# A change to a kernel

A Trainium2 kernel in Tile for eight cores. Each change is traced through the code before it is run; then its result is given, and at the end why.

## The inputs

From the reference program:

~~~python
kernel_name = 'mk_seq_postln_d1_jaxref_r8_28d2cb'
~~~

The reference program's inputs, by name, type and shape, before any split over the cores:

~~~text
L0_attn_x: bfloat16 [4, 1024, 128]
L0_attn_W_Q: bfloat16 [128, 128]
L0_attn_W_K: bfloat16 [128, 128]
L0_attn_W_V: bfloat16 [128, 128]
L0_attn_W_O: bfloat16 [128, 128]
L0_ffn_Wg: bfloat16 [128, 8]
L0_ffn_bg: bfloat16 [8]
L0_ffn_W1: bfloat16 [8, 128, 512]
L0_ffn_b1: bfloat16 [8, 512]
L0_ffn_W2: bfloat16 [8, 512, 128]
L0_ffn_b2: bfloat16 [8, 128]
~~~

## The kernel

This version passes the check below.

~~~python
import numpy as np
from contextlib import ExitStack
from concourse import bass, mybir
from concourse.masks import make_identity
BF = mybir.dt.bfloat16
F32 = mybir.dt.float32
A = mybir.AluOpType
F = mybir.ActivationFunctionType
AX = mybir.AxisListType
B, S, D, H, DK, E, HID = 4, 1024, 128, 16, 8, 8, 512
NQ = 512
SC = 1.0 / float(np.sqrt(8.0))
def input_shard_spec():
    return {"L0_attn_x": (("core_a", "core_b"), None, None)}
def _bf16(a):
    import ml_dtypes
    return np.ascontiguousarray(a.astype(np.float32)).astype(ml_dtypes.bfloat16)
def _tables():
    theta = 1.0 / 10000.0 ** (np.arange(0, DK, 2, dtype=np.float32) / DK)
    ang = np.arange(S, dtype=np.float32)[None, :] * theta.astype(np.float32)[:, None]
    cos, sin = np.cos(ang), np.sin(ang)
    cos8 = np.concatenate([cos, cos], 0)
    sin8 = np.concatenate([-sin, sin], 0)
    ktab = np.tile(np.concatenate([cos8, cos8, sin8, sin8], 0), (4, 1))
    qfull = np.tile(np.concatenate([cos8, sin8, cos8, sin8], 0), (4, 1))
    per = np.zeros((2, 128, NQ + 64), np.float32)
    rowid = np.zeros((2, 128, 4), np.float32)
    for p in range(2):
        q = np.arange(NQ)
        rows = 2 * q + p
        per[p, :, :256] = qfull[:, rows[:256]]
        per[p, :, 256:320] = rows[None, :64] >= np.arange(128)[:, None]
        per[p, :, 320:] = qfull[:, rows[256:]]
        rowid[p] = rows.reshape(4, 128).T
    return _bf16(ktab), _bf16(per), rowid
class K:
    pass
def kernel(tc, ins, outs):
    nc = tc.nc
    x = ins["L0_attn_x"]
    out = outs[0]
    ktab_np, per_np, rowid_np = _tables()
    ktab_d = nc.inline_tensor(ktab_np, name="ktab")
    per_d = nc.inline_tensor(per_np, name="pertab")
    rowid_d = nc.inline_tensor(rowid_np, name="rowidtab")
    st = ExitStack()
    with st:
        cp = st.enter_context(tc.sbuf_pool(name="const", bufs=1))
        wp = st.enter_context(tc.sbuf_pool(name="work", bufs=3))
        pa = st.enter_context(tc.psum_pool(name="pacc", bufs=2))
        pp = st.enter_context(tc.psum_pool(name="ps", bufs=3))
        cache = {}
        def acc_tile(shape, dt, name):
            return pa.tile(shape, dt, name=name, tag="acc")
        def ct(shape, dt, name):
            if name not in cache:
                cache[name] = cp.tile(shape, dt, name=name)
            return cache[name]
        ET = mybir.EngineType
        pro = ExitStack()
        pro.enter_context(tc.manual_schedule(engines={ET.PE, ET.DVE, ET.Activation, ET.Pool, ET.SP}))
        ident = cp.tile([128, 128], BF, name="ident")
        make_identity(nc, ident[:])
        zt = cp.tile([128, 2], BF, name="zt")
        nc.vector.memset(zt[:], 0.0)
        zp = acc_tile([2, 2], F32, "zp")
        nc.tensor.matmul(zp[:], lhsT=zt[:], rhs=zt[:], start=True, stop=True)
        par_pe = nc.tensor.partition_id() % 2
        nc.tensor.matmul(zp[:], lhsT=zt[:], rhs=zt[:], start=True, stop=True)
        wqk = cp.tile([128, 2, D], BF, name="wqk")
        xT = cp.tile([128, S], BF, name="xT")
        ktab = cp.tile([128, S], BF, name="ktabs")
        per = cp.tile([128, NQ + 64], BF, name="per")
        wvT = cp.tile([128, 128], BF, name="wvT")
        woT = cp.tile([128, 128], BF, name="woT")
        nc.scalar.dma_start(wqk[:, 0, :], ins["L0_attn_W_Q"][:, :])
        nc.scalar.dma_start(wqk[:, 1, :], ins["L0_attn_W_K"][:, :])
        xk = cp.tile([128, 8, D], BF, name="xk")
        xkv = x[0].rearrange("(t s) d -> s t d", s=128)
        nc.sync.dma_start(xk[:, 0:4, :], xkv[:, 0:4, :])
        pid = nc.sync.partition_id()
        par = pid % 2
        nc.sync.dma_start(per[:, 0:320], per_d[bass.ds(par, 1), :, 0:320].rearrange("o a b -> (o a) b"))
        nc.scalar.dma_start(ktab[:, 0:512], ktab_d[:, 0:512])
        wv = cp.tile([128, D], BF, name="wv")
        nc.sync.dma_start(wv[:], ins["L0_attn_W_V"][:, :])
        nc.sync.dma_start(xk[:, 4:8, :], xkv[:, 4:8, :])
        nc.sync.dma_start(ktab[:, 512:1024], ktab_d[:, 512:1024])
        nc.sync.dma_start(per[:, 320:576], per_d[bass.ds(par, 1), :, 320:576].rearrange("o a b -> (o a) b"))
        wo = cp.tile([128, D], BF, name="wo")
        nc.sync.dma_start(wo[:], ins["L0_attn_W_O"][:, :])
        xq = cp.tile([128, 2, 2, D], BF, name="xq")
        xv = x[0].rearrange("(c k p) d -> p k c d", c=4, p=2)
        nc.sync.dma_start(xq[:].rearrange("k h m d -> k (h m) d"), xv[bass.ds(par, 1)].rearrange("o k h f -> (o k) h f"))
        rowid = cp.tile([128, 4], F32, name="rowid")
        nc.sync.dma_start(rowid[:], rowid_d[bass.ds(par, 1)].rearrange("o a b -> (o a) b"))
        wg = cp.tile([128, E], BF, name="wg")
        nc.sync.dma_start(wg[:], ins["L0_ffn_Wg"][:, :])
        wgr0 = cp.tile([128, E], BF, name="wgr0")
        nc.sync.dma_start(wgr0[:], ins["L0_ffn_Wg"][0:1, :].rearrange("a b -> (a b)").partition_broadcast(128))
        b2 = cp.tile([E, D], BF, name="b2")
        nc.sync.dma_start(b2[:], ins["L0_ffn_b2"][:, :])
        w1 = cp.tile([128, E, HID], BF, name="w1")
        nc.sync.dma_start(w1[:], ins["L0_ffn_W1"][:, :, :].rearrange("e f h -> f e h"))
        w1r0 = cp.tile([128, E, HID], BF, name="w1r0")
        nc.sync.dma_start(w1r0[:], ins["L0_ffn_W1"][:, 0, :].partition_broadcast(128))
        w2 = cp.tile([128, E, 4, D], BF, name="w2")
        nc.sync.dma_start(w2[:], ins["L0_ffn_W2"][:, :, :].rearrange("e (c h) f -> h e c f", h=128))
        pq = cp.tile([128, H, 2, 2, 8], BF, name="pq")
        pk = cp.tile([128, H, 2, 2, 8], BF, name="pk")
        idv = ident[:].rearrange("d (h e) -> d h e", e=8)
        def build_perm(eng, a, b):
            for r in range(2):
                eng.tensor_copy(pq[:, a:b, r, 0, :], idv[:, a:b])
                eng.tensor_copy(pq[:, a:b, r, 1, 0:4], idv[:, a:b, 4:8])
                eng.tensor_copy(pq[:, a:b, r, 1, 4:8], idv[:, a:b, 0:4])
            for r in range(2):
                eng.tensor_copy(pk[:, a:b, 0, r, :], idv[:, a:b])
                eng.tensor_copy(pk[:, a:b, 1, r, 0:4], idv[:, a:b, 4:8])
                eng.tensor_copy(pk[:, a:b, 1, r, 4:8], idv[:, a:b, 0:4])
        build_perm(nc.gpsimd, 8, 16)
        va = cp.tile([128, 8, H, 32], BF, name="va")
        nc.gpsimd.memset(va[:, 0:4], 1.0)
        nc.gpsimd.memset(va[:, 4:8], 1.0)
        onec = cp.tile([128, 1], BF, name="onec")
        nc.gpsimd.memset(onec[:], 1.0)
        mhalf = cp.tile([128, 2], F32, name="mhalf")
        nc.gpsimd.memset(mhalf[:], -0.5)
        iot = cp.tile([128, 2, E], F32, name="iot")
        nc.gpsimd.iota(iot[:], pattern=[[0, 2], [1, E]], base=0, channel_multiplier=0, allow_small_or_imprecise_dtypes=True)
        mask = per[:, 256:320]
        x1h, x1l = [], []
        for part in range(2):
            th = cp.tile([128, 2, 128], BF, name=f"x1h{part}")
            nc.gpsimd.memset(th[:, :, 0:1], 1.0)
            tl = cp.tile([128, 2, 128], BF, name=f"x1l{part}")
            nc.gpsimd.memset(tl[:, :, 0:1], 0.0)
            x1h.append(th)
            x1l.append(tl)
        wgd = cp.tile([128, E], F32, name="wgd")
        wgh = cp.tile([128, E], BF, name="wgh")
        wgl = cp.tile([128, E], BF, name="wgl")
        nc.gpsimd.tensor_tensor(wgd[:], wg[:], wgr0[:], op=A.subtract)
        nc.gpsimd.tensor_copy(wgh[:], wgd[:])
        nc.gpsimd.tensor_tensor(wgl[:], wgd[:], wgh[:], op=A.subtract)
        nc.gpsimd.dma_start(wgh[0:1], ins["L0_ffn_bg"][:][None, :])
        wqp0 = cp.tile([128, 2, 128], BF, name="wqp0")
        wqpr = cp.tile([128, 2, 384], BF, name="wqpr")
        q2 = cp.tile([128, 4, NQ], BF, name="q2")
        k2 = cp.tile([128, 4, S], BF, name="k2")
        xTq = xT[:].rearrange("d (k p) -> d k p", p=2)
        def pad_mm(ps, a, b):
            for i, pm in enumerate((pq, pk)):
                nc.tensor.matmul(ps[:, i, 0:32 * (b - a)], lhsT=wqk[:, i, :], rhs=pm[:, a:b].rearrange("d h a b e -> d (h a b e)"), start=True, stop=True)
        def xtrans(h):
            ps = acc_tile([128, 4, 128], BF, "xT_ps")
            for t in range(4):
                nc.tensor.transpose(ps[:, t, :], xk[:, 4 * h + t, :], ident[:])
            nc.vector.tensor_copy(xT[:, h * 512:(h + 1) * 512], ps[:].rearrange("d t s -> d (t s)"))
        def wtrans(dst, src, copy):
            ps = acc_tile([128, 128], BF, "wt_ps")
            nc.tensor.transpose(ps[:], src[:], ident[:])
            copy(dst[:], ps[:])
        def wpad(i, g):
            return wqp0[:, i, :] if g == 0 else wqpr[:, i, (g - 1) * 128:g * 128]
        def project_big(g, h):
            ps = pp.tile([128, 2, 512], F32, name="pj", tag="sc", offset=0)
            nc.tensor.matmul(ps[:, 0, 0:256].rearrange("p (k o) -> p k o", o=1), lhsT=wpad(0, g),
                             rhs=xTq[:, 256 * h:256 * h + 256, bass.ds(par_pe, 1)],
                             start=True, stop=True)
            nc.tensor.matmul(ps[:, 1, :], lhsT=wpad(1, g), rhs=xT[:, h * 512:(h + 1) * 512], start=True, stop=True)
            nc.vector.tensor_tensor(q2[:, g, h * 256:(h + 1) * 256], ps[:, 0, 0:256], per[:, h * 320:h * 320 + 256], op=A.mult)
            nc.vector.tensor_tensor(k2[:, g, h * 512:(h + 1) * 512], ps[:, 1, :], ktab[:, h * 512:(h + 1) * 512], op=A.mult)
        def project_k(g, h):
            pk_ = acc_tile([128, 512], F32, "pjk")
            nc.tensor.matmul(pk_[:], lhsT=wpad(1, g), rhs=xT[:, h * 512:(h + 1) * 512], start=True, stop=True)
            nc.vector.tensor_tensor(k2[:, g, h * 512:(h + 1) * 512], pk_[:], ktab[:, h * 512:(h + 1) * 512], op=A.mult)
        def project_q(gs, h):
            n = len(gs)
            pq_ = acc_tile([128, n, 256], F32, "pjq")
            for i, g in enumerate(gs):
                nc.tensor.matmul(pq_[:, i, :].rearrange("p (k o) -> p k o", o=1), lhsT=wpad(0, g),
                                 rhs=xTq[:, 256 * h:256 * h + 256, bass.ds(par_pe, 1)],
                                 start=True, stop=True)
            nc.vector.tensor_tensor(q2[:, gs[0]:gs[0] + n, h * 256:(h + 1) * 256], pq_[:],
                                    per[:, h * 320:h * 320 + 256].unsqueeze(1).broadcast_to([128, n, 256]), op=A.mult)
        def vproj(h, copy):
            ps = acc_tile([128, 4, 128], F32, "pv")
            for t in range(4):
                tt = 4 * h + t
                nc.tensor.matmul(ps[:, t, :], lhsT=xT[:, tt * 128:(tt + 1) * 128], rhs=wvT[:], start=True, stop=True)
            copy(va[:, 4 * h:4 * h + 4, :, 0:8], ps[:].rearrange("s t (h e) -> s t h e", e=8))
        o = cp.tile([128, 4, 128], BF, name="o")
        rz = cp.tile([128, 2, 2, H], F32, name="rz")
        class Acc:
            def __init__(self, part, gp):
                self.t = None
                self.part = part
                self.gp = gp
                self.first = [True] * 4
            def pv(self, rhs, t, g, j, q0, n):
                if self.t is None:
                    self.t = acc_tile([128, 2, 256], F32, f"acc{self.part}{self.gp}")
                nc.tensor.matmul(self.t[32 * j:32 * j + 32, g - 2 * self.gp, q0:q0 + n], lhsT=va[:, t, 4 * g + j, :], rhs=rhs,
                                 start=self.first[j], stop=True, skip_group_check=True)
                self.first[j] = False
            def normalize(self):
                part, gp = self.part, self.gp
                ob = wp.tile([128, 2, 256], BF, name="ob", bufs=2)
                nc.vector.tensor_copy(ob[:], self.t[:])
                yield
                tp_ = acc_tile([128, 2, 2, 4, 32], BF, "ob_ps")
                for c in range(2):
                    for gg in range(2):
                        nc.tensor.transpose(tp_[:, c, gg].rearrange("q j e -> q (j e)"), ob[:, gg, c * 128:(c + 1) * 128], ident[:])
                yield
                rv = rz[:, part, :, 8 * gp:8 * gp + 8]
                tv = tp_[:].rearrange("q c g j e -> q c (g j) e")
                nc.vector.reciprocal(rv, tv[:, :, :, 8])
                nc.vector.tensor_tensor(o[:, 2 * part:2 * part + 2, 64 * gp:64 * gp + 64].rearrange("p c (j e) -> p c j e", e=8),
                                        tv[:, :, :, 0:8], rv.unsqueeze(3).broadcast_to([128, 2, 8, 8]), op=A.mult)
        ahead = []
        def take():
            if not ahead:
                ahead.append([pp.tile([128, 2, 512], F32, name="sc", tag="sc", offset=0) for _ in range(2)])
            return ahead.pop()
        def warm(n):
            if not ahead:
                ahead.append([pp.tile([128, 2, 512], F32, name="sc", tag="sc", offset=0) for _ in range(2)])
            while n > 0:
                nc.tensor.matmul(ahead[0][0][:, 0, 0:min(n, 512)], lhsT=ident[:], rhs=xT[:, 0:min(n, 512)], start=True, stop=True)
                n -= 512
        def pair(acc, g, pieces, masked):
            base = 256 * acc.part
            sc = take()
            for (t, co, qo, n) in pieces:
                for j in range(4):
                    nc.tensor.matmul(sc[j // 2][:, j % 2, co:co + n],
                                     lhsT=k2[32 * j:32 * j + 32, g, t * 128:(t + 1) * 128],
                                     rhs=q2[32 * j:32 * j + 32, g, qo:qo + n],
                                     start=True, stop=True)
            pts, ms = [], []
            for jp in range(2):
                pt = wp.tile([128, 2, 512], BF, name="pt", bufs=10)
                nc.scalar.activation(pt[:], sc[jp][:], F.Exp, scale=SC)
                def msk(pt=pt):
                    v = pt[:].rearrange("p j (a b) -> p j a b", b=128)[:, :, 0:4:3, 0:64]
                    mv = mask.rearrange("p (a b c) -> p a b c", a=1, b=1).broadcast_to([128, 2, 2, 64])
                    nc.vector.tensor_tensor(v, v, mv, op=A.mult)
                pts.append(pt)
                if masked:
                    ms.append(msk)
            def fin():
                for (t, co, qo, n) in pieces:
                    for j in range(4):
                        acc.pv(pts[j // 2][:, j % 2, co:co + n], t, g, j, qo - base, n)
            return ms, fin
        def odd_pair(acc, gp):
            part = acc.part
            sc = take()
            for gg in range(2):
                for i in range(2):
                    t = 4 * part + 2 * i + 1
                    for j in range(4):
                        nc.tensor.matmul(sc[j // 2][:, j % 2, gg * 128 + 64 * i:gg * 128 + 64 * i + 64],
                                         lhsT=k2[32 * j:32 * j + 32, 2 * gp + gg, t * 128:(t + 1) * 128],
                                         rhs=q2[32 * j:32 * j + 32, 2 * gp + gg, 64 * t:64 * t + 64],
                                         start=True, stop=True)
            pts, ms = [], []
            for jp in range(2):
                pt = wp.tile([128, 2, 4, 64], BF, name="pto", bufs=4)
                nc.scalar.activation(pt[:], sc[jp][:, :, 0:256].rearrange("p j (i c) -> p j i c", i=4), F.Exp, scale=SC)
                def msk(pt=pt):
                    mv = mask.rearrange("p (a b c) -> p a b c", a=1, b=1).broadcast_to([128, 2, 4, 64])
                    nc.vector.tensor_tensor(pt[:], pt[:], mv, op=A.mult)
                pts.append(pt)
                ms.append(msk)
            def fin():
                for gg in range(2):
                    for i in range(2):
                        t = 4 * part + 2 * i + 1
                        for j in range(4):
                            acc.pv(pts[j // 2][:, j % 2, 2 * gg + i, :], t, 2 * gp + gg, j, 64 * t - 256 * part, 64)
            return ms, fin
        UA = [(0, 0, 0, 256), (1, 256, 128, 128), (2, 384, 128, 128)]
        UB = [[(0, 0, 256, 256), (1, 256, 256, 256)],
              [(2, 0, 256, 256), (3, 256, 256, 256)],
              [(4, 0, 256, 256), (5, 256, 384, 128), (6, 384, 384, 128)]]
        pvs_ = []
        def step(res):
            ms, f = res
            pvs_.append((ms, f))
        def drain(n):
            while len(pvs_) > n:
                ms, f = pvs_.pop(0)
                f()
        def emit_masks():
            for ms, _ in pvs_:
                while ms:
                    ms.pop(0)()
        def run(gen, n=99):
            for _ in range(n):
                if next(gen, StopIteration) is StopIteration:
                    break
        accs = {(p, gp): Acc(p, gp) for p in range(2) for gp in range(2)}
        def prep_w1():
            nc.gpsimd.tensor_tensor(w1[:], w1[:], w1r0[:], op=A.subtract)
            nc.gpsimd.dma_start(w1[0:1], ins["L0_ffn_b1"][:, :][None, :, :])
        def big_mm(g, h):
            ps = pp.tile([128, 2, 512], F32, name="pj", tag="sc", offset=0)
            nc.tensor.matmul(ps[:, 0, 0:256].rearrange("p (k o) -> p k o", o=1), lhsT=wpad(0, g),
                             rhs=xTq[:, 256 * h:256 * h + 256, bass.ds(par_pe, 1)],
                             start=True, stop=True)
            nc.tensor.matmul(ps[:, 1, :], lhsT=wpad(1, g), rhs=xT[:, h * 512:(h + 1) * 512], start=True, stop=True)
            return ps
        def big_mul(ps, g, h):
            nc.vector.tensor_tensor(q2[:, g, h * 256:(h + 1) * 256], ps[:, 0, 0:256], per[:, h * 320:h * 320 + 256], op=A.mult)
            nc.vector.tensor_tensor(k2[:, g, h * 512:(h + 1) * 512], ps[:, 1, :], ktab[:, h * 512:(h + 1) * 512], op=A.mult)
        build_perm(nc.vector, 0, 8)
        xtrans(0)
        w0 = acc_tile([128, 2, 128], F32, "wps0")
        pad_mm(w0, 0, 4)
        nc.scalar.copy(wqp0[:], w0[:])
        w1_ = acc_tile([128, 2, 128], F32, "wps1")
        pad_mm(w1_, 4, 8)
        nc.scalar.copy(wqpr[:, :, 0:128], w1_[:])
        pjq0 = pp.tile([128, 2, 512], F32, name="pjq0", tag="sc", offset=0)
        nc.tensor.matmul(pjq0[:, 0, 0:256].rearrange("p (k o) -> p k o", o=1), lhsT=wpad(0, 0),
                         rhs=xTq[:, 0:256, bass.ds(par_pe, 1)], start=True, stop=True)
        pjk0 = pp.tile([128, 2, 512], F32, name="pjk0", tag="sc", offset=0)
        nc.tensor.matmul(pjk0[:, 0, :], lhsT=wpad(1, 0), rhs=xT[:, 0:512], start=True, stop=True)
        nc.vector.tensor_tensor(q2[:, 0, 0:256], pjq0[:, 0, 0:256], per[:, 0:256], op=A.mult)
        for a_ in (0, 256):
            nc.vector.tensor_tensor(k2[:, 0, a_:a_ + 256], pjk0[:, 0, a_:a_ + 256], ktab[:, a_:a_ + 256], op=A.mult)
        pj1 = big_mm(1, 0)
        step(pair(accs[0, 0], 0, UA, True))
        big_mul(pj1, 1, 0)
        wtrans(wvT, wv, nc.vector.tensor_copy)
        vproj(0, nc.vector.tensor_copy)
        emit_masks()
        step(pair(accs[0, 0], 1, UA, True))
        xtrans(1)
        emit_masks()
        pro.close()
        attm = ExitStack()
        attm.enter_context(tc.manual_schedule(engines={ET.PE, ET.Activation}))
        prep_w1()
        project_q([0, 1], 1)
        step(odd_pair(accs[0, 0], 0))
        emit_masks()
        w2_ = acc_tile([128, 2, 256], F32, "wps2")
        pad_mm(w2_, 8, 16)
        nc.vector.tensor_copy(wqpr[:, :, 128:384], w2_[:])
        step(pair(accs[1, 0], 0, UB[0], False))
        drain(2)
        project_k(0, 1)
        warm(256)
        step(pair(accs[1, 0], 0, UB[1], False))
        drain(2)
        n00 = accs[0, 0].normalize()
        run(n00, 1)
        project_k(1, 1)
        warm(256)
        step(pair(accs[1, 0], 1, UB[0], False))
        drain(2)
        run(n00)
        warm(256)
        step(pair(accs[1, 0], 1, UB[1], False))
        drain(2)
        vproj(1, nc.vector.tensor_copy)
        warm(256)
        step(pair(accs[1, 0], 0, UB[2], True))
        emit_masks()
        drain(2)
        project_q([2, 3], 0)
        warm(256)
        step(pair(accs[1, 0], 1, UB[2], True))
        emit_masks()
        drain(2)
        wtrans(woT, wo, nc.vector.tensor_copy)
        project_k(2, 0)
        warm(256)
        step(odd_pair(accs[1, 0], 0))
        emit_masks()
        project_k(3, 0)
        drain(2)
        step(pair(accs[0, 1], 2, UA, True))
        emit_masks()
        project_q([2, 3], 1)
        drain(2)
        warm(256)
        step(pair(accs[0, 1], 3, UA, True))
        emit_masks()
        drain(2)
        n10 = accs[1, 0].normalize()
        run(n10, 1)
        project_k(2, 1)
        warm(256)
        step(odd_pair(accs[0, 1], 1))
        emit_masks()
        run(n10)
        drain(2)
        T = [K(), K()]
        def lnstats(src, nm, ms=(0, 1)):
            stt = ct([128, 2, 6], F32, f"st{nm}")
            mv = ct([128, 2, 2], F32, f"mv{nm}")
            rs = ct([128, 2], F32, f"rs{nm}")
            a, b = ms[0], ms[-1] + 1
            for m in ms:
                nc.vector.bn_stats(stt[:, m, :], src[:, m, :])
            for m in ms:
                nc.vector.bn_aggr(mv[:, m, :], stt[:, m, :])
            nc.vector.tensor_scalar(rs[:, a:b], mv[:, a:b, 1], 1e-5, None, op0=A.add)
            nc.gpsimd.tensor_tensor(rs[:, a:b], rs[:, a:b], mhalf[:, a:b], op=A.pow)
            return mv, rs
        def post(part):
            k = T[part]
            n = str(part)
            k.ac = ct([128, 2, 128], F32, "ac" + n)
            k.live = set()
            oT_ps = acc_tile([128, 2, 128], BF, "oT_ps")
            for c in range(2):
                nc.tensor.transpose(oT_ps[:, c, :], o[:, 2 * part + c, :], ident[:])
            oT = ct([128, 256], BF, "oT" + n)
            nc.vector.tensor_copy(oT[:], oT_ps[:].rearrange("p c q -> p (c q)"))
            yield
            oTv = oT[:].rearrange("e (m k) -> e m k", m=2)
            y_ps = acc_tile([128, 2, 128], F32, "y_ps")
            for m in range(2):
                nc.tensor.matmul(y_ps[:, m, :], lhsT=oTv[:, m, :], rhs=woT[:], start=True, stop=True)
            xr = ct([128, 2, 128], F32, "xr" + n)
            nc.vector.tensor_tensor(xr[:], y_ps[:], xq[:, part], op=A.add)
            mv, rs = lnstats(xr, "a" + n)
            yield
            xh, xl = x1h[part], x1l[part]
            for m in range(2):
                nc.vector.tensor_scalar(xh[:, m, 1:128], xr[:, m, 1:128], mv[:, m, 0:1], rs[:, m:m + 1], op0=A.subtract, op1=A.mult)
            yield
            xT_ps = acc_tile([128, 1, 2, 128], BF, "xlT_ps")
            k.xf = ct([128, 2, 2, 128], BF, "xf" + n)
            for m in range(2):
                nc.tensor.transpose(xT_ps[:, 0, m, :], xh[:, m, :], ident[:])
            nc.vector.tensor_copy(k.xf[:, 0], xT_ps[:, 0])
            yield
            k.x1 = ct([128, 2, 128], F32, "x1" + n)
            for m in range(2):
                nc.vector.tensor_scalar(k.x1[:, m, :], xr[:, m, :], mv[:, m, 0:1], rs[:, m:m + 1], op0=A.subtract, op1=A.mult)
            nc.vector.tensor_tensor(xl[:, :, 1:128], k.x1[:, :, 1:128], xh[:, :, 1:128], op=A.subtract)
            yield
            xL_ps = acc_tile([128, 2, 128], BF, "xL_ps")
            for m in range(2):
                nc.tensor.transpose(xL_ps[:, m, :], xl[:, m, :], ident[:])
            nc.vector.tensor_copy(k.xf[:, 1], xL_ps[:])
            yield
            lg_ps = acc_tile([128, 2, E], F32, "lg_ps")
            for m in range(2):
                nc.tensor.matmul(lg_ps[:, m, :], lhsT=k.xf[:, 0, m, :], rhs=wgh[:], start=True, stop=False)
                nc.tensor.matmul(lg_ps[:, m, :], lhsT=k.xf[:, 0, m, :], rhs=wgl[:], start=False, stop=False)
                nc.tensor.matmul(lg_ps[:, m, :], lhsT=k.xf[:, 1, m, :], rhs=wgh[:], start=False, stop=True)
            lg = ct([128, 2, E], F32, "lg" + n)
            nc.vector.tensor_copy(lg[:], lg_ps[:])
            mx = ct([128, 2, 8], F32, "mx" + n)
            ix = ct([128, 2, 8], mybir.dt.uint32, "ix" + n)
            for m in range(2):
                nc.vector.max(mx[:, m, :], lg[:, m, :])
            ex = ct([128, 2, E], F32, "exl" + n)
            th = ct([128, 2, E], F32, "th" + n)
            nc.vector.tensor_tensor(ex[:], lg[:], mx[:, :, 0:1].broadcast_to([128, 2, E]), op=A.subtract)
            yield
            nc.scalar.activation(th[:], ex[:], F.Tanh, scale=0.5)
            for m in range(2):
                nc.vector.max_index(ix[:, m, :], mx[:, m, :], lg[:, m, :])
            ixf = ct([128, 2, 2], F32, "ixf" + n)
            nc.vector.tensor_copy(ixf[:], ix[:, :, 0:2])
            m0 = ct([128, 2, E], F32, "m0" + n)
            m1 = ct([128, 2, E], F32, "m1" + n)
            nc.vector.tensor_tensor(m0[:], iot[:], ixf[:, :, 0:1].broadcast_to([128, 2, E]), op=A.is_equal)
            nc.vector.tensor_tensor(m1[:], iot[:], ixf[:, :, 1:2].broadcast_to([128, 2, E]), op=A.is_equal)
            nc.vector.tensor_tensor(m0[:], m0[:], m1[:], op=A.add)
            nc.vector.tensor_scalar(m1[:], m0[:], 1e-8, None, op0=A.add)
            yield
            nc.vector.tensor_scalar(ex[:], th[:], -1.0, 1.0, op0=A.mult, op1=A.add)
            nc.vector.reciprocal(ex[:], ex[:])
            nc.vector.scalar_tensor_tensor(ex[:], th[:], 1.0, ex[:], op0=A.add, op1=A.mult)
            nc.vector.tensor_tensor(m1[:], m1[:], ex[:], op=A.mult)
            den = ct([128, 2], F32, "den" + n)
            nc.vector.tensor_reduce(den[:], m1[:], op=A.add, axis=AX.X)
            nc.vector.tensor_tensor(m0[:], m0[:], ex[:], op=A.mult)
            nc.vector.reciprocal(den[:], den[:])
            k.sel = ct([128, 2, E], F32, "sel" + n)
            nc.vector.tensor_tensor(k.sel[:], m0[:], den[:].unsqueeze(2).broadcast_to([128, 2, E]), op=A.mult)
            selb = ct([128, 2, E], BF, "selb" + n)
            nc.vector.tensor_copy(selb[:], k.sel[:])
            yield
            sT_ps = acc_tile([E, 2, 128], BF, "sT_ps")
            for m in range(2):
                nc.tensor.transpose(sT_ps[:, m, :], selb[:, m, :], ident[:])
            sT = ct([E, 2, 128], BF, "sT" + n)
            nc.vector.tensor_copy(sT[:], sT_ps[:])
            yield
            bb_ps = acc_tile([128, 2, 128], F32, "bb_ps")
            for m in range(2):
                nc.tensor.matmul(bb_ps[:, m, :], lhsT=sT[:, m, :], rhs=b2[:], start=True, stop=True)
            nc.vector.tensor_tensor(k.ac[:], bb_ps[:], (k.ac if k.live else k.x1)[:], op=A.add)
            k.live = {0, 1}
        post0 = post(0)
        n01 = accs[0, 1].normalize()
        seq_b = [(2, 0), (2, 1), (2, 2), (3, 2), ("odd", 1), (3, 0), (3, 1)]
        for i, (g, ui) in enumerate(seq_b):
            acc = accs[1, 1]
            step(odd_pair(acc, ui) if g == "odd" else pair(acc, g, UB[ui], ui == 2))
            emit_masks()
            if i == 1:
                run(n01)
            if i in (2, 3, 6):
                run(post0, 1)
            drain(1 if i == 0 else 2)
            if i == 0:
                project_k(3, 1)
                run(n01, 1)
            if i < 6:
                warm((128, 128, 128, 640, 384, 384)[i])
            if i in (2, 4, 5):
                run(post0, 2 if i == 4 else 1)
        ov = out[:, :, :].rearrange("b (h m k p) d -> h m k b (p d)", h=2, m=2, p=2)
        def wsl(w, e, c):
            if isinstance(e, int):
                return w[:, e, c, :] if w is w2 else w[:, e, c]
            v = w[:, bass.ds(e, 1)]
            return v[:, 0, c, :] if w is w2 else v[:, 0, c]
        class Hps:
            def __init__(self):
                self.t = pp.tile([128, 2, 512], F32, name="hps", tag="hps", offset=4096, bufs=2)
            def __getitem__(self, k):
                v = self.t[:].rearrange("p b (c q) -> p (b c) q", q=256)
                return v if k == slice(None) else v[k]
        def new_hps():
            return Hps()
        def w1_mm(part, e, ps=None):
            xf2 = T[part].xf[:, 0].rearrange("f m k -> f (m k)")
            if ps is None:
                ps = new_hps()
            for c in range(4):
                nc.tensor.matmul(ps[:, c, :], lhsT=wsl(w1, e, slice(c * 128, (c + 1) * 128)), rhs=xf2, start=True, stop=True)
            return ps
        def gelu_half(ps, hT, m):
            nc.scalar.activation(hT[:, :, m * 128:(m + 1) * 128], ps[:, :, m * 128:(m + 1) * 128] if not isinstance(ps, Hps) else ps[:][:, :, m * 128:(m + 1) * 128], F.Gelu_apprx_tanh)
        def gelu(ps, hT=None):
            if hT is None:
                hT = wp.tile([128, 4, 256], BF, name="hT", bufs=8)
            nc.scalar.activation(hT[:], ps[:], F.Gelu_apprx_tanh)
            return hT
        def w2_mm(part, e, hT, ms=(0, 1)):
            k = T[part]
            if part == 1 and (e in (2, 3, 6) or ms == (0,)):
                yo = acc_tile([128, 2, 256], F32, "yoa")[:, :, 0:128]
            else:
                yo = pp.tile([128, 2, 256], F32, name="yo", tag="yo", offset=0, bufs=2)[:, :, 0:128]
            for m in ms:
                for c in range(4):
                    nc.tensor.matmul(yo[:, m, :], lhsT=hT[:, c, m * 128:(m + 1) * 128], rhs=wsl(w2, e, c), start=(c == 0), stop=(c == 3))
            for m in ms:
                nc.vector.scalar_tensor_tensor(k.ac[:, m, :], yo[:, m, :], (k.sel[:, m, e:e + 1] if isinstance(e, int) else k.sel[:, m, bass.ds(e, 1)]),
                                               (k.ac if m in k.live else k.x1)[:, m, :], op0=A.mult, op1=A.add)
                k.live.add(m)
        evs = {}
        for part in range(2):
            for m in range(2):
                evs[part, m] = cp.tile([128, 8, 128], BF, name=f"ev{part}{m}")
        def norm2(part, ms=(0, 1)):
            fin = ct([128, 2, 128], BF, f"fin{part}")
            src = T[part].ac
            mv, rs = lnstats(src, f"b{part}{ms[0]}", ms)
            for m in ms:
                (nc.vector if part else nc.gpsimd).tensor_scalar(fin[:, m, :], src[:, m, :], mv[:, m, 0:1], rs[:, m:m + 1], op0=A.subtract, op1=A.mult)
            return fin
        def send(part, fin):
            e0, e1 = evs[part, 0], evs[part, 1]
            with tc.collective(replica_groups=[list(range(8))], shared_outs=[e0[:], e1[:]], sems=2) as cc:
                for m, ev in enumerate((e0, e1)):
                    cc.remote_dma_broadcast_einops(ev[:], fin[:, m, :], remote_sem=cc.sems[m], repeat="R p f -> S p R f")
                for m, ev in enumerate((e0, e1)):
                    cc.wait_inc(cc.sems[m], 16, acquire=[ev[:]])
            for m, ev in enumerate((e0, e1)):
                nc.sync.dma_start(ov[part, m], ev[:].rearrange("k (b p) d -> k b (p d)", p=2))
        def slow_attention():
            kid = ct([128, S], F32, "kid")
            nc.gpsimd.iota(kid[:], pattern=[[1, S]], base=0, channel_multiplier=0, allow_small_or_imprecise_dtypes=True)
            k2x = ct([32, H, S], BF, "k2x")
            q2x = ct([32, H, NQ], BF, "q2x")
            k2v = k2x[:].rearrange("r (g j) s -> r g j s", j=4)
            q2v = q2x[:].rearrange("r (g j) s -> r g j s", j=4)
            for j in range(4):
                nc.sync.dma_start(k2v[:, :, j, :], k2[32 * j:32 * j + 32, :, :])
                nc.sync.dma_start(q2v[:, :, j, :], q2[32 * j:32 * j + 32, :, :])
            mb = ct([128, S], F32, "mb")
            ssb = ct([128, S], F32, "ssb")
            pb = ct([128, S], BF, "pb")
            ptb = ct([128, 8, 128], BF, "ptb")
            vh = ct([128, 8, 9], BF, "vh")
            nm = ct([128, 1], F32, "nm")
            rr = ct([128, 1], F32, "rr")
            with tc.For_i(0, H, 1) as h:
                nc.vector.tensor_copy(vh[:], va[:, :, bass.ds(h, 1), 0:9].rearrange("p t o e -> p t (o e)"))
                with tc.For_i(0, 4, 1) as c:
                    nc.vector.tensor_scalar(mb[:], kid[:], rowid[:, bass.ds(c, 1)], -3.0e38, op0=A.is_gt, op1=A.mult)
                    for k0 in range(0, S, 512):
                        sps = acc_tile([128, 512], F32, "s_ps")
                        nc.tensor.matmul(sps[:], lhsT=q2x[:, bass.ds(h, 1), bass.ds(c * 128, 128)].rearrange("r o q -> r (o q)"),
                                         rhs=k2x[:, bass.ds(h, 1), k0:k0 + 512].rearrange("r o q -> r (o q)"), start=True, stop=True)
                        nc.vector.tensor_tensor(ssb[:, k0:k0 + 512], sps[:], mb[:, k0:k0 + 512], op=A.add)
                    nc.vector.tensor_reduce(nm[:], ssb[:], op=A.max, axis=AX.X)
                    nc.vector.tensor_scalar(nm[:], nm[:], -SC, None, op0=A.mult)
                    nc.scalar.activation(pb[:], ssb[:], F.Exp, bias=nm[:], scale=SC)
                    tps = acc_tile([128, 8, 128], BF, "t_ps")
                    for t in range(8):
                        nc.tensor.transpose(tps[:, t, :], pb[:, t * 128:(t + 1) * 128], ident[:])
                    nc.vector.tensor_copy(ptb[:], tps[:])
                    pvs = acc_tile([128, 9], F32, "pv_ps")
                    for t in range(8):
                        nc.tensor.matmul(pvs[:], lhsT=ptb[:, t, :], rhs=vh[:, t, :], start=(t == 0), stop=(t == 7))
                    nc.vector.reciprocal(rr[:], pvs[:, 8:9])
                    nc.vector.tensor_scalar(o[:, bass.ds(c, 1), bass.ds(8 * h, 8)].rearrange("p o e -> p (o e)"), pvs[:, 0:8], rr[:], None, op0=A.mult)
        flag = cp.tile([1, 1], mybir.dt.int32, name="flag")
        def check_flag():
            rzf = rz[:].rearrange("p a c h -> p (a c h)")
            ok1 = cp.tile([128, 64], BF, name="ok1")
            ok2 = cp.tile([128, 64], BF, name="ok2")
            nc.vector.tensor_scalar(ok1[:], rzf, 1e-30, None, op0=A.is_ge)
            nc.vector.scalar_tensor_tensor(ok2[:], rzf, 1e20, ok1[:], op0=A.is_le, op1=A.mult)
            yield
            cps = acc_tile([1, 64], F32, "cnt_ps")
            nc.tensor.matmul(cps[:], lhsT=onec[:], rhs=ok2[:], start=True, stop=True)
            cf = cp.tile([1, 1], F32, name="cntf")
            nc.vector.tensor_reduce(cf[:], cps[:], op=A.add, axis=AX.X)
            nc.vector.tensor_copy(flag[:], cf[:])
        hp, hT = {}, {}
        order = [(p, e) for p in range(2) for e in range(E)]
        done = [0]
        def ensure_w1(i):
            if i < 16 and order[i] not in hp:
                hp[order[i]] = w1_mm(*order[i])
        def w2_to(n):
            while done[0] < min(n, 16):
                k = order[done[0]]
                w2_mm(k[0], k[1], hT[k])
                done[0] += 1
        def fast(gen, n=99):
            with tc.high_priority():
                run(gen, n)
        n11 = accs[1, 1].normalize()
        ensure_w1(0)
        drain(1)
        run(post0, 2)
        ensure_w1(1)
        drain(0)
        wy = pp.tile([128, 2, 256], F32, name="yo", tag="yo", offset=0, bufs=2)
        for _ in range(2):
            nc.tensor.matmul(wy[:].rearrange("p m d -> p (m d)"), lhsT=ident[:], rhs=xT[:, 0:512], start=True, stop=True)
        attm.close()
        st.enter_context(tc.manual_schedule(engines={ET.Activation}))
        fast(n11, 1)
        hT[0, 0] = gelu(hp[0, 0])
        fast(n11)
        ensure_w1(2)
        chk = check_flag()
        post1 = post(1)
        hT[0, 1] = gelu(hp[0, 1])
        fast(post1, 1)
        ensure_w1(3)
        run(chk, 1)
        NG = 4
        for i in range(2, 8 + NG):
            hT[order[i]] = gelu(hp[order[i]])
            if i == 2:
                run(chk)
            if i < 10:
                fast(post1, 1)
            ensure_w1(i + 2)
            w2_to(i - 1)
            if i == 3:
                run(post0)
            if i == 4:
                with tc.high_priority():
                    _, (count,) = nc.values_load_multi_w_load_instructions(flag[:], engines=[ET.PE, ET.DVE, ET.Activation, ET.Pool, ET.SP], min_val=0, max_val=8192, bass_reorder=False)
            if i == 8:
                tc.mark_branch_hint_location("guard", hint="LikelyTaken")
        nd = done[0] - 8
        with tc.If(count < 8192, label="guard"):
            slow_attention()
            run(post(0))
            run(post(1), 9)
            scratch = hp[1, NG]
            hx = wp.tile([128, 4, 256], BF, name="hT", bufs=8)
            with tc.For_i(0, E, 1) as e:
                w1_mm(0, e, scratch)
                gelu(scratch, hx)
                w2_mm(0, e, hx)
            for e in range(NG):
                w1_mm(1, e, scratch)
                if e < nd:
                    gelu(scratch, hx)
                    w2_mm(1, e, hx)
                else:
                    gelu(scratch, hT[1, e])
            w1_mm(1, NG, scratch)
            w1_mm(1, NG + 1, hp[1, NG + 1])
        fin0 = norm2(0)
        fast(post1)
        for i in range(8 + NG, 15):
            hT[order[i]] = gelu(hp[order[i]])
            ensure_w1(i + 2)
            w2_to(i - 1)
            if i == 8 + NG:
                send(0, fin0)
        hT[1, 7] = wp.tile([128, 4, 256], BF, name="hT", bufs=8)
        for m in range(2):
            gelu_half(hp[1, 7], hT[1, 7], m)
        w2_to(15)
        for m in range(2):
            w2_mm(1, 7, hT[1, 7], (m,))
            fin1 = norm2(1, (m,))
        send(1, fin1)
~~~

## The check

Each version is built for the chip and then run in the instruction-level simulator with its race detector on. The run must end, and the outputs must be finite and agree with the reference within bounds. A version can fail by a data race, a semaphore race, a deadlock, NaN or inf, wrong values, a read of memory that it has not written, or a refusal by the build. The simulator fills memory that was never written with NaN and refuses most reads of bytes that still belong to an earlier tile. Tile gives a tile its slot at its first write; tiles of one tag take their slots in the order in which the code first writes them, while other ready work may be reordered; a deadlock over slots is found when the kernel is built.

## Change 1, to the kernel above

~~~diff
--- before.py
+++ after.py
@@ -550,19 +550,24 @@
                 hT = wp.tile([128, 4, 256], BF, name="hT", bufs=8)
             nc.scalar.activation(hT[:], ps[:], F.Gelu_apprx_tanh)
             return hT
-        def w2_mm(part, e, hT, ms=(0, 1)):
-            k = T[part]
-            if part == 1 and (e in (2, 3, 6) or ms == (0,)):
-                yo = acc_tile([128, 2, 256], F32, "yoa")[:, :, 0:128]
-            else:
-                yo = pp.tile([128, 2, 256], F32, name="yo", tag="yo", offset=0, bufs=2)[:, :, 0:128]
+        def w2_pe(part, e, hT, ms=(0, 1), yo=None):
+            if yo is None:
+                if part == 1 and (e in (2, 3, 6) or ms == (0,)):
+                    yo = acc_tile([128, 2, 256], F32, "yoa")
+                else:
+                    yo = pp.tile([128, 2, 256], F32, name="yo", tag="yo", offset=0, bufs=2)
             for m in ms:
                 for c in range(4):
-                    nc.tensor.matmul(yo[:, m, :], lhsT=hT[:, c, m * 128:(m + 1) * 128], rhs=wsl(w2, e, c), start=(c == 0), stop=(c == 3))
+                    nc.tensor.matmul(yo[:, m, 0:128], lhsT=hT[:, c, m * 128:(m + 1) * 128], rhs=wsl(w2, e, c), start=(c == 0), stop=(c == 3))
+            return yo
+        def w2_acc(part, e, yo, ms=(0, 1)):
+            k = T[part]
             for m in ms:
-                nc.vector.scalar_tensor_tensor(k.ac[:, m, :], yo[:, m, :], (k.sel[:, m, e:e + 1] if isinstance(e, int) else k.sel[:, m, bass.ds(e, 1)]),
+                nc.vector.scalar_tensor_tensor(k.ac[:, m, :], yo[:, m, 0:128], (k.sel[:, m, e:e + 1] if isinstance(e, int) else k.sel[:, m, bass.ds(e, 1)]),
                                                (k.ac if m in k.live else k.x1)[:, m, :], op0=A.mult, op1=A.add)
                 k.live.add(m)
+        def w2_mm(part, e, hT, ms=(0, 1)):
+            w2_acc(part, e, w2_pe(part, e, hT, ms), ms)
         evs = {}
         for part in range(2):
             for m in range(2):
@@ -669,15 +674,19 @@
         fast(post1, 1)
         ensure_w1(3)
         run(chk, 1)
-        NG = 4
+        NG, ND = 6, 2
+        yos = []
         for i in range(2, 8 + NG):
             hT[order[i]] = gelu(hp[order[i]])
             if i == 2:
                 run(chk)
             if i < 10:
                 fast(post1, 1)
-            ensure_w1(i + 2)
-            w2_to(i - 1)
+            if i + 2 < 8 + NG:
+                ensure_w1(i + 2)
+            w2_to(min(i - 1, 8))
+            if 10 <= i < 10 + ND:
+                yos.append(w2_pe(1, i - 10, hT[1, i - 10]))
             if i == 3:
                 run(post0)
             if i == 4:
@@ -685,12 +694,11 @@
                     _, (count,) = nc.values_load_multi_w_load_instructions(flag[:], engines=[ET.PE, ET.DVE, ET.Activation, ET.Pool, ET.SP], min_val=0, max_val=8192, bass_reorder=False)
             if i == 8:
                 tc.mark_branch_hint_location("guard", hint="LikelyTaken")
-        nd = done[0] - 8
         with tc.If(count < 8192, label="guard"):
             slow_attention()
             run(post(0))
             run(post(1), 9)
-            scratch = hp[1, NG]
+            scratch = new_hps()
             hx = wp.tile([128, 4, 256], BF, name="hT", bufs=8)
             with tc.For_i(0, E, 1) as e:
                 w1_mm(0, e, scratch)
@@ -698,21 +706,19 @@
                 w2_mm(0, e, hx)
             for e in range(NG):
                 w1_mm(1, e, scratch)
-                if e < nd:
-                    gelu(scratch, hx)
-                    w2_mm(1, e, hx)
-                else:
-                    gelu(scratch, hT[1, e])
-            w1_mm(1, NG, scratch)
-            w1_mm(1, NG + 1, hp[1, NG + 1])
+                gelu(scratch, hx if e < ND else hT[1, e])
+                if e < ND:
+                    w2_pe(1, e, hx, yo=yos[e])
+        ensure_w1(8 + NG)
+        ensure_w1(9 + NG)
+        for e in range(ND):
+            w2_acc(1, e, yos[e])
+        done[0] = 8 + ND
+        hT[order[14]] = gelu(hp[order[14]])
+        w2_to(12)
         fin0 = norm2(0)
-        fast(post1)
-        for i in range(8 + NG, 15):
-            hT[order[i]] = gelu(hp[order[i]])
-            ensure_w1(i + 2)
-            w2_to(i - 1)
-            if i == 8 + NG:
-                send(0, fin0)
+        run(post1)
+        send(0, fin0)
         hT[1, 7] = wp.tile([128, 4, 256], BF, name="hT", bufs=8)
         for m in range(2):
             gelu_half(hp[1, 7], hT[1, 7], m)
~~~

### Trace

1. The hunks, in order.
 - Hunk 1 splits `w2_mm` into `w2_pe` (PE matmuls into a `yo` tile, optionally one passed in) and `w2_acc` (the VectorE accumulate into `k.ac`). The slice `0:128` moves from the tile to its uses. PSUM tags are `acc` and `yo`, as before.
 - Hunk 2 sets `NG, ND = 6, 2`. The loop now runs i = 2..13, `ensure_w1` is cut off at index 14, `w2_to` is capped at 8, and two `yos` tiles are written at i = 10 and 11.
 - Hunk 3 drops `nd`. `scratch` becomes a fresh `hps` tile inside the guard.
 - Hunk 4 reworks the replay in the guard so that it writes `hT[1, e]` or `yos[e]`. After the guard it issues `ensure_w1(14)`, `ensure_w1(15)`, both `w2_acc` calls, one gelu, `w2_to(12)`, `norm2(0)`, `run(post1)` and `send(0, fin0)`.

2. Hunk 1, shapes. `yo[:, m, 0:128]` on a `[128, 2, 256]` F32 tile names the same columns as the old sliced view. The tile is 2 x 256 x 4 = 2048 bytes, one bank. Each group has `start=(c == 0)`, and the m = 1 group starts only after the m = 0 group has finished its four matmuls. The clear of bits by the second start therefore harms nothing: the Trainium skill says that `first_mm` clears bits and not data, and m = 0 adds nothing more. The VectorE input is one PSUM operand with an SBUF scalar and an SBUF tensor, which is legal.

3. Hunk 2, the loop by hand.
 - i = 2: gelu of order[2], `ensure_w1(4)`, `w2_to(1)` does (0,0).
 - i = 7: gelu (0,7), `ensure_w1(9)`, `w2_to(6)`.
 - i = 9: gelu (1,1), `ensure_w1(11)`, `w2_to(8)` finishes (0,7); `done[0]` is 8.
 - i = 10: gelu (1,2), `ensure_w1(12)`, `w2_to(8)` does nothing, `w2_pe(1, 0, hT[1, 0])`.
 - i = 11: gelu (1,3), `ensure_w1(13)`, `w2_pe(1, 1, hT[1, 1])`.
 - i = 12, 13: gelu (1,4) and (1,5); 14 < 14 is false, so no further `w1_mm`.
 Every `hp` key is filled before its gelu: order[13] is written at i = 11 and read at i = 13.

4. Which tag do the two kept tiles use? For part 1, `e in (2, 3, 6)` is false for 0 and 1, and `ms == (0,)` is false. Both come from `pp.tile([128, 2, 256], F32, name="yo", tag="yo", offset=0, bufs=2)`. Earlier `yo` tiles, (0,0) to (0,7) and `wy`, have their last accessors before this, so the two slots are obtained. Bytes 0..4095 of the pool now hold `yos[0]` and `yos[1]`.

5. When do those two slots come back? The old code ran each accumulate directly after its matmuls, so a slot returned before the guard. Now the last accessor of each is `w2_acc(1, e, yos[e])`, which stands after the `tc.If` block. Inside the block there is also `w2_pe(1, e, hx, yo=yos[e])`, a further writer. So both slots are owned from i = 11 until past the end of the guard.

6. Does anything inside the guard need a `yo` slot? The first inner loop is `with tc.For_i(0, E, 1) as e:` with `w2_mm(0, e, hx)`. That now calls `w2_pe(0, e, hx, ms)` with `yo=None`. The test `part == 1 and ...` is false at once for part 0, so the else branch asks `pp.tile(..., tag="yo", offset=0, bufs=2)` for a third tile of the tag. Its first write is the PE matmul in the loop body. That write needs a slot of `yos[0]` or `yos[1]` to be released.

7. Can the scheduler move the releasing reads forward? `w2_acc` on `yos[e]` must follow the guarded rewrite `w2_pe(1, e, hx, yo=yos[e])`, since that writes the same tile inside the block. The block is also scheduled as a discrete unit, with no outside instruction interleaved. The matmul of `w2_mm(0, e, hx)` stands before that rewrite inside the same block. So the third `yo` waits for a release that comes after the block, and the block cannot finish without the third `yo`. This is a cycle over slots, present whatever the value of `count`, because the branch is built either way.

8. Might the `acc` tag supply this tile instead? Only part 1 may select `acc_tile`; the dynamic `e` of the part 0 loop never reaches that membership test. The cycle stays.

9. Hunk 3, `scratch = new_hps()`. The tag `hps` has two slots. The last holders, (1,4) and (1,5), are read by gelu at i = 12 and 13, before the guard, so a slot is free. Afterwards (1,6) and (1,7) take the two slots, once `scratch` has its last reader in the block. This place is sound.

10. Tag `hT`, eight slots. Across the guard `hT[1, 2]` to `hT[1, 5]` are live, plus `hx`: five. `hT[1, 0]` and `hT[1, 1]` end with their `w2_pe`. Adding `hT[1, 6]` and `hT[1, 7]` stays within eight.

11. Hunk 4, values. `w2_acc(1, 0)` runs with `T[1].live` empty and so starts from `k.x1`. `post1` has been advanced 1 + 8 = 9 steps, so `k.sel` exists. Its last steps add `bb_ps` to `k.ac`, as `k.live` is then not empty. `done[0] = 10`, `w2_to(12)` does (1,2) and (1,3), and the later `w2_to(15)` does (1,4) to (1,6), followed by (1,7). No expert is skipped or doubled. `fin0` uses part 0's finished accumulator.

12. Weighing. The arithmetic, the other tags and the bookkeeping hold. The tag `yo` does not: two slots are owned by `yos` across the guard while the guarded part 0 loop asks for a third. This is certain on every schedule and is met when the kernel is built, before any simulated step. The forecast is a deadlock over the `yo` slots, reported at build.

Verdict before the run: it deadlocks (chance of passing: 4 in 100).

### Result

The version deadlocked.

~~~text
concourse.bass_interp.DeadlockException: Deadlock detected!
Tile yo_1557 (needed by I-1540, BassTileLoopBlock from kernel.py::703) is waiting for a slot of tag 'yo' (without tag= or offset=, a tile's tag is its name) of pool 'ps' (bufs=2); all of that tag's slots are held by yo_1315, yo_1331.
If the tiles on a line above must be live at the same time, raise bufs= for their tag or give some of them another tag.
If tiles on the same bytes must be live at the same time, give one of them other bytes, for example with offset= or a larger ring window.
Core 0, ins I-1568, InstMatmult from kernel.py::544 deadlocked waiting for instruction I-1556, InstActivation from kernel.py::551 to complete in instruction I-1568
Core 0, ins I-1568, InstMatmult from kernel.py::544 deadlocked waiting for instruction I-1553, InstMatmult from kernel.py::544 to start in instruction I-1568
Core 0, ins I-1568, InstMatmult from kernel.py::544 deadlocked waiting for instruction I-1555, InstMatmult from kernel.py::544 to start in instruction I-1568
Core 0, ins I-1569, InstMatmult from kernel.py::544 deadlocked waiting for instruction I-1556, InstActivation from kernel.py::551 to complete in instruction I-1569
Core 0, ins I-1569, InstMatmult from kernel.py::544 deadlocked waiting for instruction I-1554, InstMatmult from /opt
~~~

## Trying a fix

Step 7 found it: the holders `yo_1315` and `yo_1331` are the two `yos`, and `yo_1557`, needed by loop block I-1540, is the part 0 loop's tile. The try leaves one of two slots free; each kept result fills half a bank, so both fit one tile.

~~~diff
--- before.py
+++ after.py
@@ -686,6 +686,9 @@
                 ensure_w1(i + 2)
             w2_to(min(i - 1, 8))
+            if i == 10:
+                yk = pp.tile([128, 2, 256], F32, name="yo", tag="yo", offset=0, bufs=2)
+                yos += [yk[:, :, 0:128], yk[:, :, 128:256]]
             if 10 <= i < 10 + ND:
-                yos.append(w2_pe(1, i - 10, hT[1, i - 10]))
+                w2_pe(1, i - 10, hT[1, i - 10], yo=yos[i - 10])
             if i == 3:
                 run(post0)
~~~

One `yo` slot stays owned across the guard and the other serves the part 0 loop; both are back before (1,4). The new risk is four matmul groups in one bank: each must end before the next start clears bits. Expert 1's matmuls stand after expert 0's and write the same bank of the same tile, so program order should keep them apart. Columns are disjoint, and `acc`, `hps` and `hT` counts do not change. A second fault hidden by the build failure remains possible, but the recount shows none. Chance of passing: 84 in 100.

The patched version passed the check.

The run confirms that one held `yo` slot and one free slot let the kernel build, and that four groups in one bank give right values on the path that the run took; the patched version was not run on a chip. The patch cures the fault and keeps the whole change. It gives up separate banks for the two kept results. Giving the part 0 loop an `acc` tile is another place to mend, not tested.

## Why change 1 failed

The deciding rule is the check's own: a tile takes its slot at its first write, and a deadlock over slots is found when the kernel is built. The language's rule that an `If` block is scheduled as one unit keeps the later reads from releasing a slot inside it.

Before the change, `w2_mm` accumulated straight after its matmuls, so no `yo` tile was live across the guard.

On a chip. The build stops while the instructions are being ordered, so no program exists and nothing reaches a chip.

The trace in hindsight. The forecast was right, and by the real cause. Steps 5 to 7 decided it. Recounted, the bank of 2048 bytes, i = 2 to 13, `done[0]` 8 then 10, and the 1 + 8 = 9 steps of `post1` agree with the code. The deadlock itself settled only the `yo` doubt. The patched version keeps the lines that steps 9 to 11 argue about, and its pass bears out their results together, though no run tested one alone. The check does not show that it entered the guarded arm, so the values of the replay rest on reading. No step rested on left-out lines.

To carry over. When a change keeps pool tiles live across a guarded block to be read after it, check that the tag's remaining slots are enough for the other tiles of that tag inside the block, those of helper calls with default arguments included.
